# A change to a kernel

A Trainium2 kernel in raw Bass. Each change is traced through the code before it is run; then its result is given, and at the end why.

## The inputs

From the reference program:

~~~python
kernel_name = 'mk_gnn_preln_d4_gnn_r8_3bf275'
~~~

The reference program's inputs, by name, type and shape:

~~~text
x: float32 [6250, 64]
src: int32 [200000]
dst: int32 [200000]
edge_type_8: int32 [200000]
edge_weight: float32 [200000]
L0_gnn_w1: float32 [64, 64]
L0_gnn_b1: float32 [64]
L0_gnn_w2: float32 [64, 64]
L0_gnn_b2: float32 [64]
L1_gnn_W1: float32 [128, 64]
L1_gnn_b1: float32 [64]
L1_gnn_W2: float32 [64, 64]
L1_gnn_b2: float32 [64]
L2_gnn_W_self: float32 [64, 64]
L2_gnn_b_self: float32 [64]
L2_gnn_W_neigh: float32 [64, 64]
L2_gnn_b_neigh: float32 [64]
L3_gnn_basis1: float32 [4, 64, 64]
L3_gnn_comp1: float32 [8, 4]
L3_gnn_root1: float32 [64, 64]
L3_gnn_bias1: float32 [64]
L3_gnn_basis2: float32 [4, 64, 64]
L3_gnn_comp2: float32 [8, 4]
L3_gnn_root2: float32 [64, 64]
L3_gnn_bias2: float32 [64]
~~~

## The kernel

This version passes the check below. Parts that the changes do not touch are left out, as marked.

~~~python
import concourse.bass as bass
from concourse import mybir
from contextlib import ExitStack
N = 6250
E = 200000
D = 64
T = 8
NB = 4
P = 128
J = 50
NPAD = P * J
ST = 2
GH = 2
G = ST * GH
SH = P * GH
SC = ST * SH
K = 8
KD = 4
NI = -(-E // (SC * K))
NS = NI * K
EP = NS * SC
EH = EP // ST
NCH = NS * G
AW = D + T
JG = 10
NG = J // JG
# ... lines 27 to 31 left out
ROUND = 1.5 * 2.0 ** 23
# ... lines 33 to 37 left out
NGRP = -(-(NC + NPAD // WN) // P)
TP = NGRP * P
BS = P // WN
NF = 4
CW = (J + T) * WN
# ... lines 43 to 48 stand in the diff
               gcn_w1, gcn_b1, gcn_w2, gcn_b2,
               edge_w1, edge_b1, edge_w2, edge_b2,
               self_wT, self_b, neigh_wT, neigh_b,
               basis1, comp1, root1, bias1, basis2, comp2, root2, bias2, out):
    f32, f16, bf16, i32 = mybir.dt.float32, mybir.dt.float16, mybir.dt.bfloat16, mybir.dt.int32
    ALU = mybir.AluOpType
    ACT = mybir.ActivationFunctionType
    AX = mybir.AxisListType
    tab = nc.dram_tensor("node_table", [NPAD, D], f32).ap()
    ytab = nc.dram_tensor("typed_table", [NPAD * T, D], f32).ap()
    spread = nc.dram_tensor("spread_table", [EP + NPAD, AW], f32).ap()
    scans = nc.dram_tensor("scan_rows", [EP, D], f32).ap()
    flags_d = nc.dram_tensor("keep_and_type_rows", [2, EP], bf16).ap()
# ... lines 62 to 67 stand in the diff
            return ctx.enter_context(nc.sbuf_tensor(name, shape, dt))
        def sem(name):
            return ctx.enter_context(nc.semaphore(name))
        src_i = sb("src_i", [P, NCH + K * G], i32)
        srct_i = sb("srct_i", [P, NCH + K * G], i32)
        wgt_inv = sb("wgt_inv", [P, 2 * NCH])
        wgt_s, inv_s = wgt_inv[:, 0:NCH], wgt_inv[:, NCH:2 * NCH]
# ... lines 75 to 82 left out
        ax = big[:, 2 * J * D:].rearrange("p (j d) -> p j d", d=AW)
        cnt = sb("cnt", [P, J, T])
# ... lines 85 to 106 left out
        nodes = sb("nodes_in_groups", [P, NS])
# ... lines 108 to 110 left out
        picked = sb("picked_nodes", [P, D, JB])
        ident = sb("ident", [P, P])
        lower = sb("lower", [P, P])
        iota_hi = sb("iota_hi", [P, P, HQ], f16)
        iota_r = sb("iota_r", [P, CW, HQ], f16)
        ones16 = sb("ones16", [P, 1], bf16)
# ... lines 117 to 123 stand in the diff
        eb2 = sb("eb2", [P, 1])
        wz = [sb(f"wz{n}", [P, 2, T * D]) for n in range(2)]
        tsl = sb("tsl", [P, 2, JG * D])
        zrow = 16 * AW
        zero = tsl[:, :, :].rearrange("p b n -> p (b n)")[:, 0:zrow]
        bas = [sb(f"bas{n}", [P, NB, D]) for n in range(2)]
        com = [sb(f"com{n}", [P, T, NB]) for n in range(2)]
# ... lines 131 to 138 stand in the diff
        group_t = scn[:, :, :].rearrange("p b n -> p (b n)")[0:NS // 4, 0:2 * P].bitcast(f16)
        row_h = sb("row_half", [P, J])
        row_u = sb("row_edge", [P, J])
        row_q = sb("row_pair", [P, J])
        row_k = sb("row_superchunk", [P, J])
# ... lines 144 to 150 stand in the diff
        fst_k = sb("first_steps", [CP, CK])
        fst_g = sb("first_groups", [CP, HB])
# ... lines 153 to 157 left out
        chunk_i = sb("chunk_index", [P, NGRP], i32)
        slot_i = sb("slot_index", [P, NGRP, 2], i32)
# ... lines 160 to 162 left out
        slr = sb("slot_rows", [P, 2, AW])
        slt = sb("slot_scans", [AW, 2, P])
        chk = gat[:, 0:2, :, :, :].rearrange("p k g t d -> p (k g t d)")
        cst = gat[:, :, :, :, :].rearrange("p (b x) g t d -> p b (x g t d)", b=2)
        srw = dmp[:, 0:2, :, :, :].rearrange("p k t g d -> p k (t g d)")[:, :, 0:AW]
        cuts = [KD * G * AW] + [2 * G * D] * 2 + [2 * SH] * 5
# ... lines 169 to 176 stand in the diff
        wprod = shared[:, 0:T * NB * D].rearrange("p (t b o) -> p t b o", t=T, b=NB)
        row_t = shared[:, 0:NCH]
        keep_r = shared[:, NCH:NCH + NCH // 2].bitcast(bf16)
        typ_r = shared[:, 2 * NCH:2 * NCH + NCH // 2].bitcast(bf16)
        acc = [a.bitcast(bf16).rearrange("p (j n) -> p j n", j=J + T)
               for a in (shared[:, 0:aw], big[:, x3w:x3w + aw])]
        ps = ctx.enter_context(nc.psum_tensor("ps", [P, 8 * 512], f32))
        def bank(n, w=512):
            return ps[:, 512 * n:512 * n + w]
# ... lines 186 to 191 left out
        s_const = sem("constants_made")
# ... lines 193 to 254 left out
        s_scan = sem("superchunks_scanned")
        s_back = sem("scans_transposed_back")
        s_evac = sem("scan_rows_evacuated")
        s_dump = [sem(f"scan_rows_dumped{h}") for h in range(KD // 2)]
        s_keep = [sem(f"keep_loaded{h}") for h in range(KD // 2)]
        s_axe = [sem(f"spread_rows_loaded{h}") for h in range(KD // 2)]
        s_axc = sem("spread_rows_split")
        s_cross = sem("crossing_rows_masked")
        s_crs = sem("crossing_rows_summed")
        s_mid = sem("middle_row_loaded")
        s_fil = sem("target_rows_filled")
        s_hsum = sem("edge_hidden_summed")
        s_tpr = sem("type_products_made")
# ... lines 268 to 273 stand in the diff
        s_lt = sem("node_groups_transposed")
        s_lc = sem("node_transposes_copied")
# ... lines 276 to 289 left out
        MLP = 1
# ... lines 291 to 295 left out
        def nth(q):
            return q - 1
# ... lines 298 to 330 left out
        def since(eng, semaphore, value):
            if not isinstance(value, int) or value > 0:
                eng.wait_ge(semaphore, value)
# ... lines 334 to 345 left out
        def eights(eng, body, lag=0, tail=0):
# ... lines 347 to 350 left out
            with eng.Fori(1, NI - tail) as c:
                for n in range(K):
                    unit(c, n, lambda m: True)
            for c in range(NI - tail, NI):
                for n in range(K):
                    unit(c, n, lambda m: True)
            for n in range(lag):
                unit(NI, n, lambda m, n=n: m > n)
# ... lines 359 to 365 stand in the diff
            for g in range(2):
                unit(g)
# ... lines 368 to 372 left out
        def is_at(s, unit):
            return isinstance(s, int) and s == unit
# ... lines 375 to 383 left out
        def place(s, c, n, ahead):
            c1, n1 = c + (n + ahead) // K, (n + ahead) % K
# ... lines 386 to 400 left out
        def _(sp):
            sp.dma_start(src_i[:, 0:NCH], src).then_inc(s_edge, 16)
            sp.dma_start(fst[:, :].bitcast(i32).unsqueeze(2),
                         dst_row.rearrange("a (b e) -> (a b e)", e=32).rearrange("(p c e) -> p c e", c=CK, e=CH)[:, :, 0:1],
                         allow_slow_non_contiguous=True).then_inc(s_fst, 16)
            sp.dma_start(xs[:, :, :], x.rearrange("(p j) d -> p j d", j=J)).then_inc(s_x, 16)
            sp.dma_start(row_d.bitcast(i32), dst_row).then_inc(s_row, 16)
            sp.dma_start(row_p.bitcast(i32), prev_row).then_inc(s_row, 16)
# ... lines 409 to 414 stand in the diff
            for n, row in enumerate((keep_r, typ_r)):
                sp.dma_start(flags_d[n, :].rearrange("(p m) -> p m", p=P), row).then_inc(s_rowd, 16)
            sp.wait_ge(s_kpd, 16)
            sp.dma_start(keep0[0:AW, :], keep_d.rearrange("g u -> (g u)")[None, :].to_broadcast([AW, TP])).then_inc(s_kpl, 16)
            sp.wait_ge(s_zs, 1)
            for n, (w, b) in {"g1": (gcn_w1, gcn_b1), "g2": (gcn_w2, gcn_b2),
# ... lines 421 to 425 left out
                if b is not None:
                    sp.dma_start(bias[n][:, :], b[None, :].to_broadcast([P, D])).then_inc(s_w, 16)
            for h in range(ST):
                sp.dma_start(eb2[D * h:D * h + D, :], edge_b2[:, None]).then_inc(s_w, 16)
            for n, (ba, co) in enumerate(((basis1, comp1), (basis2, comp2))):
                for h in range(2):
                    sp.dma_start(bas[n][D * h:D * h + D, :, :], ba.rearrange("b i o -> i b o")).then_inc(s_w, 16)
                sp.dma_start(com[n][:, :, :], co[None, :, :].to_broadcast([P, T, NB])).then_inc(s_w, 16)
            sp.wait_ge(s_chk, 16)
            for z in range(zero_parts):
                r = min(zero_per, zero_rows - z * zero_per)
                sp.dma_start(spread[z * zero_per:z * zero_per + r, :].rearrange("(p r) d -> p (r d)", p=P),
                             zero[:, 0:r // P * AW]).then_inc(s_zero, 16)
# ... lines 439 to 441 left out
            sp.dma_start(ax, sums_d[0:NPAD, :].rearrange("(p j) d -> p j d", j=J)).then_inc(s_ax, 16)
            sp.dma_start(wgt_s, wgt).then_inc(s_wgt, 16)
            def table(q, rows):
                for g in range(NG):
                    c = slice(g * JG, g * JG + JG)
                    sp.wait_ge(s_tabrdy, (q - 1) * NG + g + 1)
                    sp.dma_start(tab.rearrange("(p j) d -> p j d", j=J)[:, c, :], rows[:, c, :]).then_inc(s_tab, 16)
            def typed_table(m):
                rows = ytab.rearrange("(p j t) d -> p j (t d)", j=J, t=T)
                for y in range(J // 5):
# ... lines 452 to 466 stand in the diff
                             ).then_inc(s_axe[h], 16)
            def load_groups(c, h):
                rows = group_d[bass.ds(c * K + h * KD, KD), :].rearrange("k e -> (k e)")[None, :].to_broadcast([P, KD * P])
                sp.dma_start(grows[:, KD * h:KD * h + KD, :].rearrange("p k e -> p (k e)"), rows).then_inc(s_grl[h], 16)
            def edge_pass(q):
                if BY_PRODUCT[q]:
                    sp.wait_ge(s_grd, 16)
                    since(sp, s_msk, products_until(q, 0, 0))
                    for h in range(2):
                        load_groups(0, h)
# ... lines 477 to 499 stand in the diff
                eights(sp, step, 0, 1)
                for h in range(2):
                    sp.wait_ge(s_dump[h], 32 * NI * q)
                sp.dma_start(mid[:, :], scans[MIDROW:MIDROW + 1, :].to_broadcast([P, D])).then_inc(s_mid, 16)
# ... lines 504 to 515 left out
            for h in range(KD // 2):
                sp.wait_ge(s_keep[h], flags_loaded(NPASS, h, 0))
            sp.wait_ge(s_out, 16 * NG)
        @block.gpsimd
        def _(pool):
            loose = {"allow_small_or_imprecise_dtypes": True}
# ... lines 522 to 531 left out
            nc.gpsimd.memset(ones[:, :], 1.0).then_inc(s_iota, 1)
            nc.gpsimd.memset(ident[:, :], 0.0)
            nc.gpsimd.memset(lower[:, :], 0.0).then_inc(s_const, 1)
            pool.wait_ge(s_const, 1)
            nc.gpsimd.affine_select(out=ident[:, :], in_=ident[:, :], compare_op=ALU.not_equal, fill=1.0,
                                    base=0, pattern=[[-1, P]], channel_multiplier=1)
            nc.gpsimd.affine_select(out=lower[:, :], in_=lower[:, :], compare_op=ALU.is_ge, fill=1.0,
                                    base=0, pattern=[[-1, P]], channel_multiplier=1).then_inc(s_const, 1)
            nc.gpsimd.memset(zero, 0.0)
            for b in bd.values():
                nc.gpsimd.memset(b[:, :], 0.0)
            for w in wz:
                nc.gpsimd.memset(w[:, :, :], 0.0)
# ... lines 545 to 554 stand in the diff
                ins.then_inc(s_cen, 1)
                pool.wait_ge(s_cen, passed[0])
            def sums(rows, result):
                w = D // 2
                while w:
                    to = ws[:, :, 0:w] if w > 1 else result.unsqueeze(2)
                    follow(nc.gpsimd.tensor_tensor(to, rows[:, :, 0:w], rows[:, :, w:2 * w], ALU.add))
                    rows, w = ws, w // 2
# ... lines 563 to 570 left out
            def gather_chunks(x):
                nc.gpsimd.indirect_dma_start(chk[:, :], None, ctab[:, :],
                                             bass.IndirectOffsetOnAxis(ap=chunk_i[:, x:x + 1], axis=0)).then_inc(s_chk, 16)
# ... lines 574 to 578 left out
            for b in range(2):
                pool.wait_ge(s_ctd[b], 16 * 2 * ST)
# ... lines 581 to 589 left out
            def edge_pass(q):
# ... lines 591 to 596 left out
                def step(s, c, k, live):
                    pool.wait_ge(s_idx, nth(q) * IDXF + s + 1)
# ... lines 599 to 609 left out
                for h in range(KD // 2):
                    pool.wait_ge(s_dump[h], 32 * NI * q)
                if q == MLP:
                    pool.wait_ge(s_endi, 1)
                for j in range(J):
                    nc.gpsimd.indirect_dma_start(es[:, j, :], None, scans[:, :],
                                                 bass.IndirectOffsetOnAxis(ap=end_i[:, j:j + 1], axis=0)
                                                 ).then_inc(s_ends[j // JG], 16)
            pool.wait_ge(s_zero, 16 * zero_parts)
            for j in range(J):
                if j % JG == 0:
# ... lines 621 to 626 stand in the diff
        def _(act):
            roots = [0]
# ... lines 629 to 632 left out
            def keep_transposed(name, g):
                c = ORDER_T.index((name, g))
                act.wait_ge(s_lt, c + 1)
                since(act, s_lm, features_used(c))
                nc.scalar.copy(tsl[:, c % 2, :], wide(c % 2)).then_inc(s_lc, 1)
            def typed(m, g, some=range(JG)):
                for j in range(g * JG + some[0], g * JG + some[-1] + 1):
                    act.wait_ge(s_ym, m * J + j + 1)
                    y = j // 5
                    since(act, s_yd[y % 2], 16 * (m * NG + y // 2))
                    nc.scalar.copy(ysl[:, y % 2, j % 5, :], bank(4 + j % 2)).then_inc(s_ya, 1)
            def group(g):
                return slice(g * JG, g * JG + JG)
            def edge_pass(q):
                lag = 3 if q == MLP else 1
                def step(s, c, n, live):
                    b, k = n % 2, n % KD
# ... lines 650 to 666 stand in the diff
                    if live(lag):
                        c1, n1 = lagged(c, n, lag)
                        k1 = n1 % KD
                        act.wait_ge(s_back, nth(q) * NS + s - lag + 1)
                        since(act, s_dump[k1 // 2], 16 * (nth(q) * NI * 2 + c1 * 2 + n1 // KD))
                        nc.scalar.copy(dmp[:, k1, :, :, :],
                                       bank(2 + k1 % 2, G * D).rearrange("p (g t d) -> p t g d", g=GH, t=ST)
                                       ).then_inc(s_evac, 1)
                        if k1 % 2:
                            act.wait_ge(s_evac, nth(q) * NS + s - lag + 1)
# ... lines 677 to 681 left out
            for n in range(4 * ST):
# ... lines 683 to 689 left out
                act.wait_ge(s_cte, GH * n + GH)
                rows = ctab[(n // 4 * NS + n % 4 * (NS // 4)) * 2:(n // 4 * NS + (n % 4 + 1) * (NS // 4)) * 2, :]
                act.dma_start(rows.rearrange("(s u) n -> s (u n)", u=2), cst[0:NS // 4, n % 2, :]).then_inc(s_ctd[n % 2], 16)
            act.wait_ge(s_grt, 1)
            nc.scalar.copy(group_t, bank(1)[0:NS // 4, :]).then_inc(s_grk, 1)
# ... lines 695 to 704 left out
            def keep_slot_rows(b, h, live):
# ... lines 706 to 708 left out
                nc.scalar.copy(srw[:, h, :], bank(7, AW)).then_inc(s_srw, 1)
# ... lines 710 to 774 left out
        def _(dve):
            v = nc.vector
            chained, roots = [0], [0]
            def link(ins):
                chained[0] += 1
                ins.then_inc(s_v, 1)
                dve.wait_ge(s_v, chained[0])
# ... lines 782 to 789 left out
            def rows(a, n=J):
# ... lines 791 to 910 left out
            def mask_sources(g):
                dve.wait_ge(s_chk, 16 * (g + 1))
                since(dve, s_kt, g)
                v.scalar_tensor_tensor(out=klm[:, :], in0=chk[:, 0:CH], scalar=sc_w[:, bass.ds(g, 1)], in1=chk[:, CH:2 * CH],
                                       op0=ALU.is_equal, op1=ALU.mult).then_inc(s_klm, 1)
# ... lines 916 to 923 left out
            dve.wait_ge(s_ctt, GH * 4 * ST)
            for n in range(3):
                last = v.tensor_copy(x3[:, :, n * D:n * D + D], ws[:, :, :])
                if n < 2:
                    link(last)
                    link(v.tensor_tensor(ws[:, :, :], ws[:, :, :], x3[:, :, n * D:n * D + D], ALU.subtract))
            last.then_inc(s_x3, 1)
# ... lines 931 to 940 stand in the diff
                for n in range(2):
                    for b in range(NB):
                        last = v.tensor_tensor(wprod[:, :, b, :], bas[n][:, b, :].unsqueeze(1).to_broadcast([P, T, D]),
                                               com[n][:, :, b:b + 1].to_broadcast([P, T, D]), ALU.mult)
                    link(last)
                    for h in range(2):
                        half = slice(D * h, D * h + D)
                        last = v.tensor_reduce(out=wz[n][half, h, :].rearrange("p (t o) -> p t o", t=T),
                                               in_=wprod[half, :, :, :].rearrange("p t b o -> p t o b"),
                                               axis=AX.X, op=ALU.add)
                    link(last)
            def sum_terms(b, h, live):
# ... lines 953 to 957 left out
                v.tensor_copy(slr[:, h, D:AW], bank(4 + h)[:, 3 * D:3 * D + T]).then_inc(s_sum, 1)
# ... lines 959 to 993 left out
            def split_rows(rows, c):
                def by_group(a):
                    return a[:, c, :].rearrange("p (a b) d -> p a d b", b=JB)
                for n in range(3):
                    last = v.tensor_copy(x3p[:, n, c.start // JB:c.stop // JB, :, :], by_group(rows))
                    if n < 2:
# ... lines 1000 to 1002 left out
                        rows = hs
                return last
            def mask_groups(q, s, c, n):
# ... lines 1006 to 1010 left out
                v.tensor_tensor(masks[:, n % 2, :, :], grows[:, n, :].unsqueeze(1).to_broadcast([P, JA, P]),
                                grp_id[:, :, :], ALU.is_equal).then_inc(s_msk, 1)
            def pick_nodes(q, s, c, n):
# ... lines 1014 to 1016 left out
                since(dve, s_turn, nth(q) * NS + s - (K - 1))
                since(dve, s_pick, products_until(q, c, n))
                v.scalar_tensor_tensor(out=picked[:, :, :], in0=node_id[:, :].unsqueeze(1).to_broadcast([P, D, JB]),
                                       scalar=nodes[:, bass.ds(s, 1)],
                                       in1=product_bank(q, n).rearrange("p (d b) -> p d b", b=JB),
                                       op0=ALU.is_equal, op1=ALU.mult).then_inc(s_chosen, 1)
# ... lines 1023 to 1028 stand in the diff
                    if q != MLP:
                        since(dve, s_tab, 16 * NG * 2)
                        split_rows(hs, slice(0, J)).then_inc(s_x3p, 1)
                    for s in range(3):
                        mask_groups(q, s, 0, s)
                        if s == 0:
                            pick_nodes(q, 0, 0, 0)
# ... lines 1036 to 1043 stand in the diff
                        dve.wait_ge(s_gat[n], gathered(q, s, c, n))
                        v.tensor_copy(idx[:, n, :], idx_tab[q][:, bass.ds((s + K) * G, G)]).then_inc(s_idx, 1)
                        if n in BY_PRODUCT[q] and scale is not None:
                            dve.wait_ge(s_pick, products_until(q, c, n + 1))
                        if scale is not None:
                            rows4 = gat[:, n, :, :, :].rearrange("p g t d -> p (g t) d")
                            v.tensor_tensor(rows4, rows4,
                                            scale[:, bass.ds(s * G, G)].unsqueeze(2).to_broadcast([P, G, D]),
                                            ALU.mult).then_inc(s_scl, 1)
                    if q == MLP and live(0):
                        s1, c1, n1, there = place(s, c, n, 1)
# ... lines 1055 to 1082 stand in the diff
                                             scn[:, b, SH - 1:SH], ALU.mult, op).then_inc(s_scan, 1)
                    if live(0):
                        for ahead, work in ((1, pick_nodes), (3, mask_groups)):
                            s1, c1, n1, there = place(s, c, n, ahead)
                            if there and not (q == MLP and ahead == 1):
                                work(q, s1, c1, n1)
                eights(dve, step, 1, tail=1)
            def whole(result, scale, step):
                link(v.tensor_scalar(result, result, scale, -(step - 1) / (2.0 * step), ALU.mult, ALU.add))
                link(v.tensor_scalar(result, result, ROUND, None, ALU.add))
# ... lines 1093 to 1134 left out
            def scaled_sums(c):
                v.tensor_tensor(ws[:, c, :], ax[:, c, 0:D], cols(gcnf[:, c], JG), ALU.mult).then_inc(s_lin, 1)
# ... lines 1137 to 1141 left out
            v.tensor_tensor_scan(csum[:, :], ones[:, :], deg[:, :], 0.0, ALU.mult, ALU.add).then_inc(s_tot, 1)
# ... lines 1143 to 1171 left out
            split_rows(ws, group(NG - 1)).then_inc(s_x3p, 1)
            for g in range(NG):
# ... lines 1174 to 1184 stand in the diff
                    norm(group(t - 1)).then_inc(s_tabrdy, 1)
                if t < NG:
# ... lines 1187 to 1233 left out
        def _(pe):
            pe.wait_ge(s_const, 2)
# ... lines 1236 to 1245 left out
            nc.tensor.transpose(bank(2)[0:NGRP, 2 * P:3 * P], mk[:, :], ident[:, :]).then_inc(s_stp, 1)
# ... lines 1247 to 1308 left out
            def turn_sums(b, h):
                pe.wait_ge(s_sum, b + 1)
                nc.tensor.transpose(bank(4 + h)[0:AW, 2 * P:3 * P], slr[:, h, :], ident[:, :]).then_inc(s_fwd, 1)
            def turn_scans(b, h, live):
# ... lines 1313 to 1315 left out
                nc.tensor.transpose(bank(7, AW), slt[:, h, :],
                                    ident[0:AW, 0:AW]).then_inc(s_bbk, 1)
# ... lines 1318 to 1388 left out
            def edge_pass(q):
                mlp = q == MLP
                lag = 2 if mlp else 1
# ... lines 1392 to 1397 stand in the diff
                    if groups[0] == 0:
                        pe.wait_ge(s_msk, products_until(q, c, n + 1))
                        since(pe, s_pick, picked_until(q, c, n))
# ... lines 1401 to 1407 left out
                def multiply_some(s, c, k, live, groups):
                    s1, c1, n1, there = place(s, c, k, 2)
# ... lines 1410 to 1415 left out
                def step(s, c, k, live):
                    b = k % 2
                    if live(0):
                        if wgt_tab[q] is not None:
                            pe.wait_ge(s_scl, scaled * NS + s + 1)
# ... lines 1421 to 1424 left out
                        if mlp:
                            since(pe, s_hsum, s - 1)
                        else:
                            since(pe, s_scan, nth(q) * NS + s - 1)
                        pe.sem_inc(s_go_pe, 1)
                        for g in range(GH):
                            last = nc.tensor.transpose(by_edge(bank(b, SH), g),
# ... lines 1432 to 1456 stand in the diff
                        b1 = (k - lag) % 2
                        pe.wait_ge(s_scan, nth(q) * NS + s - lag + 1)
                        since(pe, s_evac, nth(q) * NS + s - lag - 1)
                        pe.sem_inc(s_go_pe, 1)
                        for g in range(GH):
                            last = nc.tensor.transpose(bank(2 + b1)[:, g * P:g * P + P],
                                                       by_edge(scn[:, b1, :], g), ident[:, :])
                        last.then_inc(s_back, 1)
                    multiply_some(s, c, k, live, range(7 if mlp else 5, JA))
# ... lines 1466 to 1470 left out
            for t in range(NG + 1):
# ... lines 1472 to 1480 left out
                if t + 1 < NG:
                    turn("g1", t + 1, ws)
# ... lines 1483 to 1492 stand in the diff
            edge_pass(2)
            for t in range(NG + 1):
# ... lines 1495 to 1525 left out
    before = _np.concatenate([_np.full(1, -1, dst.dtype), dst[:-1]])
# ... lines 1527 to 1547 left out
~~~

## The check

Each version is built for the chip and then run in the instruction-level simulator with its race detector on. The run must end, and the outputs must be finite and agree with the reference within bounds. A version can fail by a data race, a semaphore race, a deadlock, NaN or inf, wrong values, a read of memory that it has not written, or a refusal by the build. The simulator fills memory that was never written with NaN and refuses most reads of bytes that still belong to an earlier tile.

## Change 1, to the kernel above

~~~diff
--- before.py
+++ after.py
@@ -43,6 +43,9 @@
 SLOTS = TP * WN
 JB = 5
 JA = J // JB
+SEC = 8
+TILE_AT = 3
+TILE_LOADS = 8 + 4
 BY_PRODUCT = {1: (1, 4, 6), 2: (0, 1, 2, 4, 5, 6), 3: (), 4: ()}
 MIDROW = (EH - SH * 2) * ST + (P - 1) * 2 * G + G + GH - 1
 def gnn_kernel(nc, x, src, dst, typ, wgt, dst_row, prev_row, typ_row,
@@ -62,6 +65,7 @@
     ctab = nc.dram_tensor("chunk_table", [NC, NF * CH], f32).ap()
     keep_d = nc.dram_tensor("step_keeps", [NGRP, P], bf16).ap()
     group_d = nc.dram_tensor("node_group_rows", [NS, P], f16).ap()
+    edge_counts = nc.dram_tensor("boundary_counts", [ST * SEC * T, 1], f32).ap()
     sums_d = nc.dram_tensor("slot_sums", [NPAD + SLOTS, AW], f32).ap()
     with ExitStack() as ctx:
         def sb(name, shape, dt=f32):
@@ -117,7 +121,11 @@
         zeroes = sb("zeroes", [P, 1])
         nid = sb("nid", [P, J])
         typc = sb("typc", [P, 1])
-        pair = sb("pair", [P, ST])
+        typq = sb("typq", [P, 1])
+        codes = sb("codes", [P, SEC, ST])
+        pair = sb("pair", [P, SEC * ST])
+        bnd_i = sb("boundary_targets", [ST * SEC, 1], i32)
+        bnd_v = sb("boundary_values", [ST * SEC * T, 1])
         ones = sb("ones", [P, J])
         bd = {n: sb(f"bd_{n}", [P, P]) for n in ("g1", "g2", "ea", "eb", "sf", "ng", "r1", "r2", "w2")}
         bias = {n: sb(f"bias_{n}", [P, D]) for n in ("g1", "g2", "ea", "sf", "ng", "r1", "r2")}
@@ -131,8 +139,6 @@
         idx = sb("idx", [P, K, G], i32)
         gat = sb("gat", [P, K, GH, ST, D])
         flags = sb("flags", [P, 2, KD, SH], bf16)
-        keep = flags[:, 0, :, :]
-        typb = flags[:, 1, :, :]
         keep8 = flags[:, :, :, :].rearrange("p r k n -> p (r k) n")
         dmp = sb("dmp", [P, KD, ST, GH, D])
         scn = sb("scn", [P, 2, SH])
@@ -144,7 +150,7 @@
         cross = sb("cross", [P, J])
         mid = sb("mid", [P, D])
         share = sb("share", [P, JG, D])
-        crow = [sb(f"crow{n}", [P, P]) for n in range(2)]
+        crow = sb("crow", [P, P])
         oh = sb("oh", [P, 2, HB // HQ, P, HQ], f16)
         ol = sb("ol", [P, 2, HB // HQ, CW, HQ], f16)
         fst = sb("first_targets", [CP, CK])
@@ -169,8 +175,10 @@
         shared = sb("shared", [P, max(sum(cuts), 2 * 5 * T * D)])
         at = [sum(cuts[:n]) for n in range(len(cuts))]
         axe = shared[:, 0:cuts[0]].rearrange("p (k t g d) -> p k t g d", k=KD, t=ST, g=GH)
-        axf, axl = (shared[:, a:a + c].rearrange("p (b g t d) -> p b g t d", b=2, g=GH, t=ST)
-                    for a, c in zip(at[1:3], cuts[1:3]))
+        axf = shared[:, at[1]:at[1] + cuts[1]].rearrange("p (b g t d) -> p b g t d", b=2, g=GH, t=ST)
+        tile_x = shared[:, at[2]:at[2] + G * SEC * T].rearrange("p (g t q d) -> p g t q d", g=GH, t=ST, q=SEC)
+        tile_f = oh[:, :, :, :, :].rearrange("p b q w i -> p (b q w i)").bitcast(bf16)[:, 0:2 * SH].rearrange(
+            "p (n e) -> p n e", n=2)
         fil, fit, tpr, hsm, zed = (shared[:, a:a + c].rearrange("p (b n) -> p b n", b=2)
                               for a, c in zip(at[3:], cuts[3:]))
         ysl = shared[:, 0:2 * 5 * T * D].rearrange("p (b j n) -> p b j n", b=2, j=5)
@@ -268,6 +276,15 @@
         s_relu = sem("edge_hidden_rectified")
         s_mlp = sem("edge_mlp_multiplied")
         s_zed = sem("edge_mlp_rectified")
+        s_bnd = sem("boundary_targets_loaded")
+        s_bgt = sem("boundary_counts_gathered")
+        s_binv = sem("boundary_counts_inverted")
+        s_bwr = sem("boundary_counts_written")
+        s_bld = sem("boundary_counts_loaded")
+        s_til = sem("section_tiles_loaded")
+        s_tit = sem("section_tiles_transposed")
+        s_tif = sem("section_counts_filled")
+        s_tic = sem("section_counts_carried")
         s_wsum = sem("inverse_counts_summed")
         s_wev = sem("inverse_counts_kept")
         s_lin = sem("node_features_ready")
@@ -359,7 +376,7 @@
         def lagged(c, n, lag):
             return (c if n >= lag else c - 1), (n - lag) % K
         def flags_loaded(q, h, i):
-            return 32 * (nth(q) * NI + (NI if q > MLP else 0) + i)
+            return 32 * (nth(q) * NI + i)
         def dense(eng, body, trail):
             def unit(g):
                 body(g, lambda m: not isinstance(g, int) or g >= m, lambda m: not isinstance(g, int) or g + m < NGRP)
@@ -409,6 +426,8 @@
             sp.dma_start(row_t.bitcast(i32), typ_row).then_inc(s_row, 16)
             sp.dma_start(dst_e.bitcast(i32), dst).then_inc(s_row, 16)
             sp.dma_start(typ_e.bitcast(i32), typ).then_inc(s_row, 16)
+            sp.dma_start(bnd_i[:, :].unsqueeze(2), dst_row.rearrange("(a b) m -> a b m", b=P // (ST * SEC))[:, 0:1, 0:1],
+                         allow_slow_non_contiguous=True).then_inc(s_bnd, 16)
             sp.wait_ge(s_kpt, 1)
             sp.dma_start(keep_d, keep_t[:, :]).then_inc(s_kpd, 16)
             sp.wait_ge(s_flag, 1)
@@ -452,15 +471,24 @@
                     c = 5 * y + 5
                     sp.wait_ge(s_ya, m * J + c)
                     sp.dma_start(rows[:, 5 * y:c, :], ysl[:, y % 2, :, :]).then_inc(s_yd[y % 2], 16)
-            def load_flags(s, h, n_rows, w):
-                slots = keep8[:, KD * h:KD * h + KD, :] if n_rows == 1 else flags[:, :, 2 * h:2 * h + 2, :]
+            def load_flags(s, h):
+                slots = keep8[:, KD * h:KD * h + KD, :]
                 for n in range(ST):
-                    row = flags_d[0:n_rows, bass.ds(n * EH + s * SH, w * SH)][None, :, :].to_broadcast([D, n_rows, w * SH])
-                    if n_rows == 1:
-                        to = slots[D * n:D * n + D, :, :].rearrange("d k n -> d (k n)").unsqueeze(1)
-                    else:
-                        to = slots[D * n:D * n + D, :, :, :].rearrange("d r k n -> d r (k n)")
+                    row = flags_d[0:1, bass.ds(n * EH + s * SH, KD * SH)][None, :, :].to_broadcast([D, 1, KD * SH])
+                    to = slots[D * n:D * n + D, :, :].rearrange("d k n -> d (k n)").unsqueeze(1)
                     sp.dma_start(to, row).then_inc(s_keep[h], 16)
+            def load_tile(c):
+                rows = spread[0:NS * SC, D:AW].rearrange("(q z p k r) d -> z k r p q d", q=SEC // 2, z=NI, p=P, k=2)
+                for odd in range(2):
+                    z, k = (odd * NI + c) // 2, (odd * NI + c) % 2
+                    for r in range(G):
+                        to = tile_x[:, r % GH, r // GH, :, :].rearrange("p (q o) d -> p o q d", o=2)
+                        sp.dma_start(to[:, odd, :, :], rows[bass.ds(z, 1), bass.ds(k, 1), r, :, :, :]).then_inc(s_til, 16)
+                for t in range(ST):
+                    for n in range(2):
+                        rows = flags_d[n:n + 1, t * EH:t * EH + EH].rearrange("a (q c e) -> a c q e", q=SEC, c=NI)
+                        row = rows[0, bass.ds(c, 1), :, :].rearrange("c q e -> q c e").to_broadcast([SEC, T, SH])
+                        sp.dma_start(tile_f[t * SEC * T:(t + 1) * SEC * T, n, :], row).then_inc(s_til, 16)
             def load_spread(s, h):
                 sp.dma_start(axe[:, 2 * h:2 * h + 2, :, :, :].rearrange("p k t g d -> p (k t g d)"),
                              spread[bass.ds(s * SC, 2 * SC), :].rearrange("(p r) d -> p (r d)", p=P)
@@ -477,23 +505,27 @@
                 if q == MLP:
                     sp.wait_ge(s_scat, 16 * J)
                 for h in range(2):
+                    load_flags(KD * h, h)
                     if q == MLP:
-                        load_flags(2 * h, h, 2, 2)
                         load_spread(2 * h, h)
-                    else:
-                        load_flags(KD * h, h, 1, KD)
+                if q == MLP:
+                    load_tile(0)
+                    sp.wait_ge(s_binv, 1)
+                    sp.dma_start(edge_counts.rearrange("(a t) n -> a (t n)", t=T), slr[0:ST * SEC, 1, 0:T]).then_inc(s_bwr, 16)
+                    sp.wait_ge(s_bwr, 16)
+                    sp.dma_start(bnd_v[:, :], edge_counts).then_inc(s_bld, 16)
                 def within(s):
                     return not isinstance(s, int) or s < NS
                 def step(s, c, n, live):
-                    if q != MLP and n % KD == 0 and live(KD) and within(s + KD):
+                    if n % KD == 0 and live(KD) and within(s + KD):
                         sp.wait_ge(s_scan, nth(q) * NS + s)
-                        load_flags(s + KD, 1 - n // KD, 1, KD)
+                        load_flags(s + KD, 1 - n // KD)
                     if q == MLP and n % 2 == 0 and within(s + KD):
                         sp.wait_ge(s_axc, s + 2)
                         load_spread(s + KD, n // 2 % 2)
-                    if q == MLP and n % 2 and within(s - 1 + KD):
-                        sp.wait_ge(s_scan, nth(q) * NS + s + 1)
-                        load_flags(s - 1 + KD, n // 2 % 2, 2, 2)
+                    if q == MLP and n == TILE_AT + 2 and (not isinstance(c, int) or c + 1 < NI):
+                        sp.wait_ge(s_tpr, c + 1)
+                        load_tile(c + 1)
                     if BY_PRODUCT[q] and n % KD == KD - 1 and (not isinstance(c, int) or c + 1 < NI):
                         since(sp, s_msk, products_until(q, c, n + 1))
                         load_groups(c + 1, n // KD)
@@ -545,10 +577,9 @@
             nc.gpsimd.memset(src_i[:, NCH:], 0)
             nc.gpsimd.memset(srct_i[:, NCH:], 0).then_inc(s_zs, 1)
             nc.gpsimd.iota(nid[:, :], [[1, J]], base=EP, channel_multiplier=J, **loose)
-            nc.gpsimd.iota(typc[:, :], [[0, 1]], base=T - D, channel_multiplier=1, **loose)
-            for n in range(ST):
-                last = nc.gpsimd.memset(crow[n][:, :], 0.0)
-            last.then_inc(s_const, 1)
+            nc.gpsimd.iota(typc[:, :], [[0, 1]], base=0, channel_multiplier=1, **loose)
+            nc.gpsimd.iota(codes[:, :, :], [[1, SEC], [SEC, ST]], base=0, channel_multiplier=0, **loose)
+            nc.gpsimd.memset(crow[:, :], 0.0).then_inc(s_const, 1)
             passed = [0]
             def follow(ins):
                 passed[0] += 1
@@ -621,6 +652,9 @@
                     pool.wait_ge(s_sprd, j // JG + 1)
                 nc.gpsimd.indirect_dma_start(spread[:, :], bass.IndirectOffsetOnAxis(ap=start_i[:, j:j + 1], axis=0),
                                              ax[:, j, :], None).then_inc(s_scat, 16)
+            pool.wait_ge(s_bnd, 16)
+            nc.gpsimd.indirect_dma_start(slr[0:ST * SEC, 0, :], None, sums_d[:, :],
+                                         bass.IndirectOffsetOnAxis(ap=bnd_i[:, 0:1], axis=0)).then_inc(s_bgt, 16)
             for q in range(1, NPASS):
                 edge_pass(q)
         @block.scalar
@@ -650,17 +684,17 @@
                     if q == MLP and live(0):
                         act.wait_ge(s_axe[k // 2], 16 * (c * 2 + n // KD + 1))
                         since(act, s_turn, nth(q) * NS + s - 1)
-                        for to, first in ((axf, 0), (axl, T)):
-                            last = nc.scalar.copy(to[:, b, :, :, :].rearrange("p g t d -> p t g d"),
-                                                  axe[:, k, :, :, first:first + D])
-                        last.then_inc(s_axc, 1)
+                        nc.scalar.copy(axf[:, b, :, :, :].rearrange("p g t d -> p t g d"), axe[:, k, :, :, 0:D]).then_inc(s_axc, 1)
                     if q == MLP and live(2):
                         act.wait_ge(s_mlp, s - 1)
-                        act.wait_ge(s_wsum, s - 1)
                         since(act, s_scan, nth(q) * NS + s - 3)
                         nc.scalar.activation(zed[:, b, :], bank(6, SH), ACT.Relu,
                                              bias=eb2[:, 0:1]).then_inc(s_zed, 1)
-                        nc.scalar.copy(inv_s[:, bass.ds((s - 2) * G, G)], bank(6)[:, SH:SH + G]).then_inc(s_wev, 1)
+                    if q == MLP and live(0) and n - 2 == TILE_AT:
+                        act.wait_ge(s_wsum, c + 1)
+                        nc.scalar.copy(inv_s.rearrange("p (q c m) -> p q c m", q=SEC, c=NI)[:, :, bass.ds(c, 1), :],
+                                       bank(6)[:, SH:SH + SEC * G].rearrange("p (q m) -> p q m", q=SEC).unsqueeze(2)
+                                       ).then_inc(s_wev, 1)
                     if q == MLP and live(1):
                         act.wait_ge(s_hsum, s)
                         nc.scalar.activation(hsm[:, 1 - b, :], hsm[:, 1 - b, :], ACT.Relu).then_inc(s_relu, 1)
@@ -931,10 +965,11 @@
             def fill_index(q):
                 v.tensor_copy(idx[:, :, :].rearrange("p k g -> p (k g)"), idx_tab[q][:, 0:K * G]).then_inc(s_idx, K)
             dve.wait_ge(s_const, 3)
-            link(v.tensor_scalar(typc[D:P, :], typc[D:P, :], -float(D), None, ALU.add))
-            link(v.memset(pair[:, :], 0.0))
-            for n in range(ST):
-                link(v.memset(pair[D * n:D * n + D, n:n + 1], 1.0))
+            link(v.tensor_scalar(typq[:, :], typc[:, :], 1.0 / T, -(T - 1) / (2.0 * T), ALU.mult, ALU.add))
+            link(v.tensor_scalar(typq[:, :], typq[:, :], ROUND, None, ALU.add))
+            link(v.tensor_scalar(typq[:, :], typq[:, :], ROUND, None, ALU.subtract))
+            link(v.scalar_tensor_tensor(out=typc[:, :], in0=typq[:, :], scalar=-float(T), in1=typc[:, :], op0=ALU.mult, op1=ALU.add))
+            link(v.tensor_scalar(pair[:, :], codes[:, :, :].rearrange("p q t -> p (q t)"), typq[:, 0:1], None, ALU.is_equal))
             dve.wait_ge(s_w, 16 * n_w)
             link(v.tensor_tensor(bd["ea"][:, :], bd["ea"][:, :], bd["eb"][:, :], ALU.subtract))
             def typed_weights():
@@ -1023,6 +1058,19 @@
                 dve.wait_ge(s_chosen, products_until(q, c, n + 1))
                 v.tensor_reduce(out=gat[:, n, GH - 1, ST - 1, :], in_=picked[:, :, :], axis=AX.X,
                                 op=ALU.add).then_inc(s_pick, 1)
+            def section_counts(s, c):
+                if is_at(s, TILE_AT):
+                    dve.wait_ge(s_bld, 16)
+                dve.wait_ge(s_tit, c + 1)
+                dve.wait_ge(s_til, 16 * TILE_LOADS * (c + 1))
+                since(dve, s_tic, c)
+                v.tensor_tensor_scan(fit[:, 0, :], tile_f[:, 0, :], bank(4)[:, SH:2 * SH], bnd_v[:, 0:1],
+                                     ALU.mult, ALU.add).then_inc(s_tif, 1)
+                dve.wait_ge(s_tif, c + 1)
+                v.tensor_copy(bnd_v[:, 0:1], fit[:, 0, SH - 1:SH]).then_inc(s_tic, 1)
+                since(dve, s_wsum, c)
+                v.scalar_tensor_tensor(out=tpr[:, 0, :], in0=tile_f[:, 1, :], scalar=typc[:, 0:1],
+                                       in1=fit[:, 0, :], op0=ALU.is_equal, op1=ALU.mult).then_inc(s_tpr, 1)
             def edge_pass(q):
                 scale = wgt_tab[q]
                 if BY_PRODUCT[q]:
@@ -1036,8 +1084,9 @@
                 link(v.memset(scn[:, 1, SH - 1:SH], 0.0))
                 if q == MLP:
                     dve.wait_ge(s_crs, 1)
-                    v.tensor_copy(fil[:, 1, SH - 1:SH], bank(6, 1))
-                    link(v.tensor_copy(fit[:, 1, SH - 1:SH], ps[:, 512 * 6 + 1:512 * 6 + 2]))
+                    link(v.tensor_copy(fil[:, 1, SH - 1:SH], bank(6, 1)))
+                if q == MLP + 2:
+                    dve.wait_ge(s_wev, NI)
                 def step(s, c, n, live):
                     b = n % 2
                     if live(0):
@@ -1055,28 +1104,29 @@
                         if there:
                             pick_nodes(q, s1, c1, n1)
                         dve.wait_ge(s_turn, nth(q) * NS + s + 1)
-                        dve.wait_ge(s_keep[n // 2 % 2], flags_loaded(q, n // 2 % 2, c * 2 + n // KD + 1))
+                        dve.wait_ge(s_keep[n // KD], flags_loaded(q, n // KD, c + 1))
                         since(dve, s_fil, s)
-                        v.tensor_tensor_scan(fil[:, b, :], keep[:, n % KD, :], bank(4 + b, SH),
-                                             fil[:, 1 - b, SH - 1:SH], ALU.mult, ALU.add)
-                        v.tensor_tensor_scan(fit[:, b, :], keep[:, n % KD, :], bank(4 + b)[:, SH:2 * SH],
-                                             fit[:, 1 - b, SH - 1:SH], ALU.mult, ALU.add).then_inc(s_fil, 1)
+                        v.tensor_tensor_scan(fil[:, b, :], keep8[:, n, :], bank(4 + b, SH),
+                                             fil[:, 1 - b, SH - 1:SH], ALU.mult, ALU.add).then_inc(s_fil, 1)
                         dve.wait_ge(s_fil, s + 1)
                         since(dve, s_mlp, s - 1)
                         v.tensor_tensor(hsm[:, b, :], bank(b, SH), fil[:, b, :], ALU.add).then_inc(s_hsum, 1)
-                        since(dve, s_wsum, s - 1)
-                        v.scalar_tensor_tensor(out=tpr[:, b, :], in0=typb[:, n % KD, :], scalar=typc[:, 0:1],
-                                               in1=fit[:, b, :], op0=ALU.is_equal, op1=ALU.mult
-                                               ).then_inc(s_tpr, 1)
+                        if is_at(s, 0):
+                            dve.wait_ge(s_bgt, 16)
+                            link(v.tensor_scalar(slr[0:ST * SEC, 1, 0:T], slr[0:ST * SEC, 0, D:AW], 1.0, None, ALU.max))
+                            v.reciprocal(slr[0:ST * SEC, 1, 0:T], slr[0:ST * SEC, 1, 0:T]).then_inc(s_binv, 1)
+                        if n == TILE_AT:
+                            section_counts(s, c)
                     if live(1):
                         c1, n1 = lagged(c, n, 1)
+                        kept = keep8[:, n1, :]
                         if q == MLP:
                             dve.wait_ge(s_zed, s)
-                            values, kept, op = zed[:, 1 - b, :], keep[:, n1 % KD, :], ALU.max
+                            values, op = zed[:, 1 - b, :], ALU.max
                         else:
                             dve.wait_ge(s_turn, nth(q) * NS + s)
                             dve.wait_ge(s_keep[n1 // KD], flags_loaded(q, n1 // KD, c1 + 1))
-                            values, kept, op = bank(1 - b, SH), keep8[:, n1, :], ALU.add
+                            values, op = bank(1 - b, SH), ALU.add
                         since(dve, s_scan, nth(q) * NS + s - 1)
                         since(dve, s_back, nth(q) * NS + s - 2)
                         v.tensor_tensor_scan(scn[:, 1 - b, :], kept, values,
@@ -1174,11 +1224,7 @@
                 c = group(g)
                 link(v.tensor_tensor(share[:, :, :], ax[:, c, 0:D], cols(cross[:, c], JG), ALU.mult))
                 link(v.tensor_reduce(out=picked[:, :, g], in_=share[:, :, :].rearrange("p j d -> p d j"), axis=AX.X, op=ALU.add))
-            link(v.tensor_tensor(cnt[:, :, :], ax[:, :, D:AW], cross[:, :].unsqueeze(2).to_broadcast([P, J, T]), ALU.mult))
-            link(v.tensor_reduce(out=crow[0][:, D:P], in_=picked[:, :, 0:NG], axis=AX.X, op=ALU.add))
-            v.tensor_copy(crow[1][:, D:P - T], crow[0][:, D + T:P])
-            v.tensor_reduce(out=crow[1][:, P - T:P], in_=cnt[:, :, :].rearrange("p j t -> p t j"), axis=AX.X,
-                            op=ALU.add).then_inc(s_cross, 1)
+            v.tensor_reduce(out=crow[:, D:P], in_=picked[:, :, 0:NG], axis=AX.X, op=ALU.add).then_inc(s_cross, 1)
             edge_pass(1)
             for t in range(NG + 1):
                 if t > 0:
@@ -1392,6 +1438,21 @@
                 scaled = sum(w is not None for w in wgt_tab[:q])
                 def by_edge(a, g):
                     return a.rearrange("d (p g) -> d g p", g=GH)[:, g, :]
+                def turn_tile(c):
+                    pe.wait_ge(s_til, 16 * TILE_LOADS * (c + 1))
+                    since(pe, s_tif, c)
+                    for g in range(GH):
+                        last = nc.tensor.transpose(by_edge(bank(4)[:, SH:2 * SH], g),
+                                                   tile_x[:, g, :, :, :].rearrange("p t q d -> p (t q d)"), ident[:, :])
+                    last.then_inc(s_tit, 1)
+                def sum_tile(c):
+                    pe.wait_ge(s_tpr, c + 1)
+                    since(pe, s_wev, c)
+                    for g in range(GH):
+                        to = bank(6)[:, SH:SH + SEC * G].rearrange("p (q g t) -> p g q t", q=SEC, g=GH)
+                        last = nc.tensor.matmul(to[:, g, :, :], by_edge(tpr[:, 0, :], g),
+                                                pair[:, :].rearrange("p (q t) -> p q t", q=SEC), start=True, stop=True)
+                    last.then_inc(s_wsum, 1)
                 def multiply_rows(s, c, n, groups=range(JA)):
                     if n not in BY_PRODUCT[q]:
                         return
@@ -1432,25 +1493,23 @@
                                                        gat[:, k, g, :, :].rearrange("p t d -> p (t d)"), ident[:, :])
                         if mlp:
                             pe.wait_ge(s_axc, s + 1)
-                            since(pe, s_tpr, s - 1)
+                            since(pe, s_fil, s - 1)
                             pe.sem_inc(s_go_pe, 1)
-                            for to, rows in ((bank(4 + b, SH), axf), (bank(4 + b)[:, SH:2 * SH], axl)):
-                                for g in range(GH):
-                                    last = nc.tensor.transpose(by_edge(to, g), rows[:, b, g, :, :].rearrange("p t d -> p (t d)"),
-                                                               ident[:, :])
+                            for g in range(GH):
+                                last = nc.tensor.transpose(by_edge(bank(4 + b, SH), g),
+                                                           axf[:, b, g, :, :].rearrange("p t d -> p (t d)"), ident[:, :])
                         last.then_inc(s_turn, 1)
+                        if mlp and k == TILE_AT:
+                            turn_tile(c)
                     multiply_some(s, c, k, live, range(0, 4 if mlp else 5))
                     if mlp and live(1):
                         pe.wait_ge(s_relu, s)
-                        since(pe, s_wev, s - 1)
+                        since(pe, s_zed, s - 1)
                         pe.sem_inc(s_go_pe, 1)
                         nc.tensor.matmul(bank(6, SH), bd["w2"][:, :], hsm[:, 1 - b, :],
                                          start=True, stop=True).then_inc(s_mlp, 1)
-                        pe.wait_ge(s_tpr, s)
-                        for g in range(GH):
-                            last = nc.tensor.matmul(bank(6)[:, SH + ST * g:SH + ST * g + ST], by_edge(tpr[:, 1 - b, :], g),
-                                                    pair[:, :], start=True, stop=True)
-                        last.then_inc(s_wsum, 1)
+                    if mlp and live(0) and k - 1 == TILE_AT:
+                        sum_tile(c)
                     if mlp:
                         multiply_some(s, c, k, live, range(4, 7))
                     if live(lag):
@@ -1483,10 +1542,7 @@
                     multiply("g1", t + 1)
             pe.wait_ge(s_le, plain_until("eb"))
             pe.wait_ge(s_cross, 1)
-            for n in range(2):
-                last = nc.tensor.matmul(ps[:, 512 * 6 + n:512 * 6 + n + 1], crow[n][:, :], ones[:, 0:1],
-                                        start=True, stop=True)
-            last.then_inc(s_crs, 1)
+            nc.tensor.matmul(bank(6, 1), crow[:, :], ones[:, 0:1], start=True, stop=True).then_inc(s_crs, 1)
             edge_pass(1)
             products("sf", hs)
             pe.wait_ge(s_le, plain_until("sf"))
~~~

### Trace

1. Hunks in order.
 - Constants: `SEC = 8`, `TILE_AT = 3`, `TILE_LOADS = 12`.
 - DRAM `edge_counts`. SBUF `typq`, `codes`, `pair` (16 columns), `bnd_i`, `bnd_v`; single `crow`; `keep`/`typb` dropped.
 - `axl` becomes `tile_x` in `shared`; `tile_f` aliases `oh`.
 - Nine semaphores, `s_bnd` to `s_tic`; `flags_loaded` loses its MLP term.
 - SP: `bnd_i` load, one-row `load_flags`, `load_tile`, count round trip through DRAM.
 - Pool: iotas, and a gather into `slr[0:16, 0, :]`.
 - ACT: `axf` only; zed loses its `s_wsum` wait; the `s_wev` copy runs once per `c`.
 - DVE: `typc`/`pair` built, `section_counts`, MLP scans reduced.
 - PE: `turn_tile` writes `bank(4)[:, SH:2*SH]`; `sum_tile` writes `bank(6)[:, SH:SH+32]`; the `s_wev` and `s_tpr` waits are replaced by `s_zed` and `s_fil`.

2. Numbers: SH=256, SC=512, NI=49, NS=392, EP=200704, EH=100352, NCH=1568. A section is 49 superchunks. For section 2q+odd, superchunk 98q+49·odd+c lies in pair 49q+(49·odd+c)//2 with half (49·odd+c)%2. At c=0, odd=1: z=24, k=1. At c=48, odd=1: z=48, k=0. Both are below their extents. The factors 4·49·128·2·4 give 200704, so indexing closes.

3. Partition codes. `typq` is p/8−7/16 rounded, which gives p//8. `typc` becomes p−8·(p//8)=p%8. `codes[q,t]=q+8t`, matching partition t·64+q·8+d in both `tile_x` and `tile_f`. `crow`'s memset raises `s_const` to 3 after the iotas in the same Pool queue; each iota and its readers concern the same partitions. `dve.wait_ge(s_const, 3)` is met. Values close.

4. Boundary values. Row 8a of `dst_row`, column 0, is edge 12544·a, the first edge of section a=t·8+q. DVE inverts `slr` with `max 1` and a link before the reciprocal. The store as "(a t)" puts type d of boundary a on partition 8a+d of `bnd_v`. If the first edge starts a target, its keep is zero and the carry is ignored. `s_bgt`, `s_binv`, `s_bwr`, `s_bld` each have one producer, waited in full. Closed.

5. Flags. MLP prologue loads units 0–3 and 4–7, 32 increments per half. At c=0 n=4 SP waits `s_scan` 4 and refills half 0 for units 8–11; at c=1 n=0 it waits 8 and refills half 1. At c=48 n=4, `within(392)` fails. Each half gets 49 loads, so `32*(nth(q)*NI+i)` agrees.

6. Could SP deadlock on `s_binv`? DVE raises it in step 0, needing keeps, spread rows and groups, all issued before that wait, and the pool gather issued before `edge_pass(1)`. No cycle. At n=5 SP waits `s_tpr` c+1, raised in DVE step n=3, whose needs are loaded four units ahead. Closed. `load_tile` gives 8+4 DMAs, 192 per `c`, as awaited.

7. Tile buffers. `tile_x` takes 256 of the 512 columns that `axl` had. Its refill waits on `s_tpr`, which follows `s_tit`, so PE's read is over. `tile_f` has the same guard. One doubt: in `load_tile`, source [8,8,256] goes to destination [64,256]; element counts agree, and whether the builder wants equal shapes is not printed. Operand engines are legal: PE, DVE and ACT alone touch PSUM.

8. Does `turn_tile` share a bank with a live read? At k=3 of c=0, unit 3 uses `bank(4 + b)` = bank 5, but `turn_tile` writes bank 4, columns 256–511. Bank 4 columns 0–255 hold unit 2, read by DVE in `v.tensor_tensor_scan(fil[:, b, :], keep8[:, n, :], bank(4 + b, SH)`, which signals `s_fil` 3.

9. What orders that read before PE? In step 3 PE waits `since(pe, s_hsum, s - 1)`, i.e. 2; `s_axc` 4; `since(pe, s_fil, s - 1)`, i.e. 2. Those cover units 0 and 1. `turn_tile` adds `s_til` 192 (the prologue load) and `s_tif` 0, skipped. ACT's fourth `s_axc` follows at most its step 2, whose `s_hsum` wait is 2. PE's `s_relu` wait in step 2 is 2. The `s_msk` wait for unit 4 follows DVE step 1. None reaches DVE step 2. Lines 1421 to 1424 are left out.

10. A middle trip, c=20, s=163: `s_fil` 162 covers units to 161, while unit 162 is in bank 4. `s_tif` 20 was met a whole trip earlier. The same gap stands at c=48. The Trainium skill's PSUM page says a TensorE write and a VectorE read in one bank and quadrant collide even on disjoint columns, and that guarding must be per bank and quadrant. Here all 128 partitions are touched by both.

11. The reverse direction: DVE scans `bank(4)[:, SH:2*SH]` in step 3. PE step 4 writes `bank(4, SH)` for unit 4 after `s_fil` 3, `s_hsum` 3 and `s_axc` 5. The section scan is issued after unit 3's hsum, so its `s_tif` is covered by none of these. Before the change both halves shared one guard, `since(pe, s_tpr, s - 1)`, and each unit's pair of halves went to its own parity's bank.

12. Bank 6: in PE step 4, unit 3's matmul raises `s_mlp` 4, then `sum_tile` writes `bank(6)` columns 256–287 after `s_tpr` 1 and `s_wev` 0. ACT step 5 reads `bank(6, SH)` after `s_mlp` 4 alone, since `act.wait_ge(s_wsum, s - 1)` is gone and the new `s_wsum` wait comes after zed. That is a TensorE write beside a ScalarE read of one bank. The later copy of the sums is followed in ACT's FIFO by the relu that PE's step 5 matmul awaits, so that side closes.

13. The copy into `inv_s` has [P,8,1,4] on both sides, with 1568=8·49·4 and (g t) order as before; `s_wev` NI is awaited at pass 3. Closed.

14. Weighing: values, counts and liveness close. Three unordered pairs within a PSUM bank remain, the earliest being PE's `turn_tile` at unit 3 against DVE's fil scan of unit 2. The columns are disjoint, so the fault is a bank conflict rather than an overlap of bytes. The unseen PE lines and the shape form in `load_tile` leave some doubt. The forecast is a data race by PSUM bank conflict in the first MLP trip.

Verdict before the run: it fails with a data race (chance of passing: 27 in 100).

### Result

The version failed with a data race.

~~~text
PsumBankConflict: PSUM bank conflict (core 0): PE WRITE(ps) and the earlier DVE READ(ps) both use PSUM bank 4, partitions 0-31, and nothing orders them: the earlier instruction is DVE instruction #1704 and engine PE is only synchronized with DVE instructions through #1702.
Prior Instruction I-6079 : DVE TensorScalarPtr wait:S[target_rows_filled]>=2 out=[dt.float32@shared_set+2176:[[5120, 128], [1, 256]]] in=[dt.bfloat16@flags_set+512:[[2048, 128], [1, 256]], dt.float32@shared_set+2687:[[5120, 128], [1, 1]], dt.float32@ps_set+2048:[[4096, 128], [1, 256]]] op0=AluOpType.mult reverse0=False op1=AluOpType.add reverse1=False apply_transpose=False is_tensor_scalar_addr=False is_scalar_tensor_tensor=True is_tensor_tensor_scan=True negate_second_output=False  update:S[target_rows_filled]++1
Current Instruction I-11210 :  PE Matmult wait:S[section_tiles_loaded]>=192 out=[dt.float32@ps_set+2304:[[4096, 128], [2, 128]]] in=[dt.float32@ident_set:[[128, 128], [1, 128]], dt.float32@shared_set+1664:[[5120, 128], [1, 128]]] start_tensor_calc=True stop_tensor_calc=True is_transpose=True tile_size=(128, 128) tile_position=(0, 0) 
~~~

## Trying a fix

Steps 8 and 9 found it: I-11210 is `turn_tile` writing `ps` bank 4 in step 3, and I-6079, DVE #1704, is the unit 2 scan there; PE knows DVE through #1702. PE needs `s_fil` at `s`. Steps 11 and 12 name two siblings, also mended.

~~~diff
--- before.py
+++ after.py
@@ -688,4 +688,6 @@
                     if q == MLP and live(2):
                         act.wait_ge(s_mlp, s - 1)
+                        if n - 2 == TILE_AT:
+                            act.wait_ge(s_wsum, c + 1)
                         since(act, s_scan, nth(q) * NS + s - 3)
                         nc.scalar.activation(zed[:, b, :], bank(6, SH), ACT.Relu,
@@ -1495,4 +1497,6 @@
                             pe.wait_ge(s_axc, s + 1)
                             since(pe, s_fil, s - 1)
+                            if k == TILE_AT + 1:
+                                pe.wait_ge(s_tif, c + 1)
                             pe.sem_inc(s_go_pe, 1)
                             for g in range(GH):
@@ -1501,4 +1505,5 @@
                         last.then_inc(s_turn, 1)
                         if mlp and k == TILE_AT:
+                            pe.wait_ge(s_fil, s)
                             turn_tile(c)
                     multiply_some(s, c, k, live, range(0, 4 if mlp else 5))
~~~

`s_fil` at `s` covers the unit 2 read before `turn_tile`; `s_tif` covers the section read before unit 4; `s_wsum`, now awaited ahead of the relu too, puts the bank 6 sums before that read. The risk is a cycle of waits, but each producer needs only work that precedes the waiting point: `sum_tile` in PE step 4 needs `s_zed` 3 from ACT step 4, not step 5. Left-out lines and unreached values remain the doubt; passing is likely. Chance of passing: 77 in 100.

The patched version passed the check.

The patch cures the fault: the run passes with unit 2's read, the section scan and the bank 6 sums each ordered, though the two sibling waits were not tested apart and the patched version was not run on a chip. From its spread transposes on, PE step 4 gives up overlap with the section scan, and ACT step 5's relu with `sum_tile`. The second `s_wsum` wait is now redundant; by the code, placing the `s_wev` copy's block ahead of the relu would also do, but that was not run.

## Why change 1 failed

The deciding rule is on the Trainium skill's PSUM page: two engines must be kept apart by bank and quadrant, not by address. Before the change both halves of a unit lay in its parity's bank under `since(pe, s_tpr, s - 1)`, and `act.wait_ge(s_wsum, s - 1)` stood before the relu's read of bank 6.

By that page an overlap raises an error even on disjoint columns, and reads mostly return wrong data. A run on a chip is harmed whenever the two overlap in time; no chip run is shown.

The trace in hindsight. Steps 8 and 9 decided it, and the run confirms their pair.

Step 2 is false at "At c=48, odd=1: z=48, k=0": (49+48) % 2 is 1, so k=1; that is still below its extent of 2.

Steps 11 and 12 name two more pairs, which the failing run did not report.

Step 7's doubt about the shapes in `load_tile` is settled for build and simulator, since the failing version was built and its run reached the transpose that waits `s_til` 192. Step 9 left open lines 1421 to 1424; the message settles that they do not order this pair.

To carry over. When a computation moves into spare columns of a PSUM bank, recount which accesses by other engines the existing waits cover in that bank and quadrant, not only in those columns.
